# Gated scans, routed window attention and Mamba layers on 64×64 feature maps

A Trainium2 kernel in Tile, and a series of changes to it. Each change is traced through the code, then its result is given.

For each of four batch items, `net_kernel` loads a 256 x 4096 feature map into the SBUF tile `x` and updates it through two attention layers and `mamba_layer`, while `grouped_mamba_layer` writes the result to `out[b]`. An attention layer normalizes, runs gated scans over strips of eight columns, picks four windows per query window with `max_index`, and gathers their keys and values from DRAM. The Mamba layers step through time in chunks of 512 or 1024, carry `halo` and `state` between chunks, and run `tensor_tensor_scan` on VectorE for each of 16 state indices. TensorE does the projections and broadcasts into PSUM tiles, which ScalarE and VectorE read out. Each layer opens its own pools and closes them at its end, and semaphores derived from the recorded accesses of each tile order the engines.

## The inputs

The reference program's inputs, by name, type and shape:

~~~text
x: float32 [4, 256, 64, 64]
L0_conv_w1a: float32 [256, 256]
L0_conv_b1a: float32 [256]
L0_conv_w2a: float32 [256, 256]
L0_conv_b2a: float32 [256]
L0_conv_w1b: float32 [256, 256]
L0_conv_b1b: float32 [256]
L0_conv_w2b: float32 [256, 256]
L0_conv_b2b: float32 [256]
L0_conv_qkv_w: float32 [768, 256]
L0_conv_qkv_b: float32 [768]
L0_conv_wo_w: float32 [256, 256]
L0_conv_wo_b: float32 [256]
L0_conv_lepe_w: float32 [256, 1, 3, 3]
L0_conv_lepe_b: float32 [256]
L1_conv_w1a: float32 [256, 256]
L1_conv_b1a: float32 [256]
L1_conv_w2a: float32 [256, 256]
L1_conv_b2a: float32 [256]
L1_conv_w1b: float32 [256, 256]
L1_conv_b1b: float32 [256]
L1_conv_w2b: float32 [256, 256]
L1_conv_b2b: float32 [256]
L1_conv_qkv_w: float32 [768, 256]
L1_conv_qkv_b: float32 [768]
L1_conv_wo_w: float32 [256, 256]
L1_conv_wo_b: float32 [256]
L1_conv_lepe_w: float32 [256, 1, 3, 3]
L1_conv_lepe_b: float32 [256]
L2_conv_pe: float32 [4096, 256]
L2_conv_order: int32 [4096]
L2_conv_norm_w: float32 [256]
L2_conv_norm_b: float32 [256]
L2_conv_in_proj_w: float32 [1024, 256]
L2_conv_conv_w: float32 [512, 4]
L2_conv_conv_b: float32 [512]
L2_conv_x_proj_w: float32 [48, 512]
L2_conv_dt_proj_w: float32 [512, 16]
L2_conv_dt_proj_b: float32 [512]
L2_conv_A_log: float32 [512, 16]
L2_conv_D: float32 [512]
L2_conv_out_proj_w: float32 [256, 512]
L3_conv_ln_g: float32 [256]
L3_conv_ln_b: float32 [256]
L3_conv_ln1_g: float32 [64]
L3_conv_ln1_b: float32 [64]
L3_conv_in_proj_w: float32 [64, 256]
L3_conv_conv_w: float32 [128, 4]
L3_conv_conv_b: float32 [128]
L3_conv_x_proj_w: float32 [128, 36]
L3_conv_dt_proj_w: float32 [4, 128]
L3_conv_dt_proj_b: float32 [128]
L3_conv_A_log: float32 [128, 16]
L3_conv_Dparam: float32 [128]
L3_conv_out_proj_w: float32 [128, 64]
L3_conv_skip_scale: float32 [1]
L3_conv_fc1_w: float32 [64, 256]
L3_conv_fc1_b: float32 [256]
L3_conv_fc2_w: float32 [256, 64]
L3_conv_fc2_b: float32 [64]
L3_conv_outc_w: float32 [256, 256]
L3_conv_bn_g: float32 [256]
L3_conv_bn_b: float32 [256]
L3_conv_bn_m: float32 [256]
L3_conv_bn_v: float32 [256]
~~~

## The kernel

This version passes the check below.

~~~python
from contextlib import ExitStack
import concourse.bass as bass
import concourse.tile as tile
from concourse import mybir
from concourse.masks import make_identity
from concourse._compat import with_exitstack
F32 = mybir.dt.float32
U32 = mybir.dt.uint32
AF = mybir.ActivationFunctionType
ALU = mybir.AluOpType
AX = mybir.AxisListType
ET = mybir.EngineType
PSUM = bass.MemoryType.PSUM
DRAM = bass.MemoryType.DRAM
P = 128
NB = 4
C = 256
S = 64
T = S * S
NW = 8
NH = 4
TOPK = 4
SCALE = C ** -0.5
DS = 16
NT = 512
W1A, W2A, W1B, W2B, WQ, WK, WV, WO = (i * C for i in range(8))
B1A, B2A, B1B, B2B, BQ, BK, BV, BO, LEPE_B, LEPE_W = 0, 2, 4, 6, 8, 10, 12, 14, 16, 18
ATT_VEC = LEPE_W + 18
M2_NW, M2_NB, M2_CW, M2_CB, M2_DTB, M2_AL, M2_D = 0, 2, 4, 20, 24, 28, 92
M2_VEC = 96
(M3_LG, M3_LB, M3_L1G, M3_L1B, M3_F1B, M3_F2B, M3_CW, M3_CB, M3_DTB, M3_AL, M3_D,
 M3_BG, M3_BB, M3_BM, M3_BV, M3_SK) = (0, 2, 4, 5, 6, 8, 9, 13, 14, 15, 31, 32, 34, 36, 38, 40)
M3_VEC = 41
class Net:
    def __init__(self, tc, ctx):
        self.tc = tc
        self.nc = nc = tc.nc
        self.const = const = ctx.enter_context(tc.tile_pool(name="const", bufs=1))
        self.small = ctx.enter_context(tc.tile_pool(name="small", bufs=2))
        self.ident = const.tile([P, P], F32, name="ident")
        make_identity(nc, self.ident)
        self.one_gn = const.tile([P, P], F32, name="one_gn")
        nc.vector.memset(self.one_gn, 1.0 / (C * S * 2))
        self.one_ln = const.tile([P, P], F32, name="one_ln")
        nc.vector.memset(self.one_ln, 1.0 / C)
        self.one_half = const.tile([P, P], F32, name="one_half")
        nc.vector.memset(self.one_half, 0.0)
        for r in (0, 64):
            nc.vector.memset(self.one_half[r : r + 64, r : r + 64], 1.0 / 64)
        self.eps = const.tile([P, 1], F32, name="eps")
        nc.vector.memset(self.eps, 1e-5)
    def gn_stats(self, x, work, psum, tag="gn_d"):
        nc = self.nc
        s1 = self.small.tile([P, 32], F32, tag="gn_s", name="gn_s1")
        nc.vector.tensor_reduce(
            s1, x.rearrange("p (n g t) -> p g n t", g=32, t=2), AX.XY, ALU.add
        )
        pm = psum.tile([P, NT], F32, tag="mm", name="gn_pm")
        wide = s1.rearrange("p (g o) -> p g o", o=1).to_broadcast([P, 32, 2])
        nc.tensor.matmul(pm[:, 0:S], self.one_gn, wide, start=True, stop=True)
        mean = self.small.tile([P, S], F32, tag="gn_mean", name="gn_mean")
        nc.vector.tensor_copy(mean, pm[:, 0:S])
        pv = psum.tile([P, NT], F32, tag="mm", name="gn_pv")
        n_part = 4
        rows = 2 * S // n_part
        xr = x.rearrange("p (n w) -> p n w", w=S)
        for k in range(n_part):
            d = work.tile([P, rows, S], F32, tag=tag, name="gn_d", bufs=2)
            nc.vector.tensor_tensor(
                d, xr[:, k * rows : (k + 1) * rows, :],
                mean.rearrange("p (o w) -> p o w", o=1).to_broadcast([P, rows, S]),
                ALU.subtract,
            )
            nc.scalar.activation(d, d, AF.Square)
            s2 = self.small.tile([P, 32], F32, tag="gn_s", name="gn_s2")
            nc.vector.tensor_reduce(
                s2, d.rearrange("p n (g t) -> p g n t", t=2), AX.XY, ALU.add
            )
            wide = s2.rearrange("p (g o) -> p g o", o=1).to_broadcast([P, 32, 2])
            nc.tensor.matmul(
                pv[:, 0:S], self.one_gn, wide, start=(k == 0), stop=(k == n_part - 1)
            )
        rstd = self.small.tile([P, S], F32, tag="gn_rstd", name="gn_rstd")
        nc.scalar.activation(rstd, pv[:, 0:S], AF.Sqrt, bias=self.eps)
        nc.vector.reciprocal(rstd, rstd)
        return mean, rstd
    def attention_layer(self, x, w_dram, v_dram, name):
        tc, nc = self.tc, self.nc
        with ExitStack() as ctx:
            wp = ctx.enter_context(tc.tile_pool(name=f"{name}_w", bufs=1))
            wt = wp.tile([P, 2, 8 * C], F32, name="att_w")
            nc.gpsimd.dma_start(wt, w_dram.rearrange("(k p) n -> p k n", p=P))
            vec = wp.tile([P, ATT_VEC], F32, name="att_v")
            nc.gpsimd.dma_start(vec, v_dram)
            half_b2b = wp.tile([P, 2], F32, name="half_b2b")
            nc.vector.tensor_scalar(half_b2b, vec[:, B2B : B2B + 2], 0.5, None, ALU.mult)
            y = wp.tile([P, 2, S, S], F32, name="att_y")
            ywin = wp.tile([P, 2, NW, NW], F32, name="att_ywin")
            self.gated_scan(x, wt, vec, half_b2b, y, ywin, name)
            self.routed_attention(x, wt, vec, y, ywin, name)
    def gated_scan(self, x, wt, vec, half_b2b, y, ywin, name):
        tc, nc = self.tc, self.nc
        with ExitStack() as ctx:
            big = ctx.enter_context(tc.tile_pool(name=f"{name}_a1", bufs=1))
            work = ctx.enter_context(tc.tile_pool(name=f"{name}_a2", bufs=2))
            psum = ctx.enter_context(tc.tile_pool(name=f"{name}_ap", bufs=8, space=PSUM))
            mean, rstd = self.gn_stats(x, work, psum)
            xn = big.tile([P, 2, S, S], F32, name="att_xn")
            xi = x.rearrange("p (c h w) -> p c w h", c=2, w=S)
            for c in range(2):
                for half in range(2):
                    ws = slice(half * 32, half * 32 + 32)
                    nc.vector.tensor_tensor(
                        xn[:, c, ws, :], xi[:, c, ws, :],
                        mean[:, ws].rearrange("p (w o) -> p w o", o=1).to_broadcast([P, 32, S]),
                        ALU.subtract,
                    )
                    nc.gpsimd.tensor_tensor(
                        xn[:, c, ws, :], xn[:, c, ws, :],
                        rstd[:, ws].rearrange("p (w o) -> p w o", o=1).to_broadcast([P, 32, S]),
                        ALU.mult,
                    )
            def conv(dst, w0, src, func, bias, scale=1.0):
                for m in range(2):
                    ps = psum.tile([P, NT], F32, tag="mm", name="conv_ps")
                    for k in range(2):
                        nc.tensor.matmul(
                            ps, wt[:, k, w0 + m * P : w0 + (m + 1) * P], src[:, k, :],
                            start=(k == 0), stop=(k == 1),
                        )
                    nc.scalar.activation(dst[:, m, :], ps, func, bias=bias[:, m : m + 1], scale=scale)
            for wj in range(NW):
                ws = slice(wj * 8, wj * 8 + 8)
                src = xn[:, :, ws, :].rearrange("p c w h -> p c (w h)")
                ha = work.tile([P, 2, NT], F32, name="ha")
                conv(ha, W1A, src, AF.Tanh, vec[:, B1A : B1A + 2])
                hb = work.tile([P, 2, NT], F32, name="hb")
                conv(hb, W1B, src, AF.Tanh, vec[:, B1B : B1B + 2])
                z = work.tile([P, 2, NT], F32, name="z")
                conv(z, W2A, ha, AF.Tanh, vec[:, B2A : B2A + 2])
                f = work.tile([P, 2, NT], F32, name="f")
                conv(f, W2B, hb, AF.Tanh, half_b2b, scale=0.5)
                nc.vector.tensor_scalar(f, f, 0.5, 0.5, ALU.mult, ALU.add)
                nc.vector.scalar_tensor_tensor(z, f, 1.0, z, ALU.subtract, ALU.mult)
                fr = f.rearrange("p c (w h) -> p c w h", h=S)
                nc.gpsimd.memset(fr[:, 0, :, S - 1 : S], 0.0)
                nc.gpsimd.memset(fr[:, 1, :, 0:1], 0.0)
                ys = y[:, :, ws, :].rearrange("p c w h -> p c (w h)")
                nc.vector.tensor_tensor_scan(
                    ys[:, 0, ::-1], f[:, 0, ::-1], z[:, 0, ::-1], 0.0, ALU.mult, ALU.subtract
                )
                nc.vector.tensor_tensor_scan(
                    ys[:, 1, :], f[:, 1, :], z[:, 1, :], 0.0, ALU.mult, ALU.subtract
                )
                for c in range(2):
                    nc.vector.tensor_reduce(
                        ywin[:, c, :, wj],
                        y[:, c, ws, :].rearrange("p j (w i) -> p w j i", i=8),
                        AX.XY, ALU.add,
                    )
    def routed_attention(self, x, wt, vec, y, ywin, name):
        tc, nc = self.tc, self.nc
        with ExitStack() as ctx:
            big = ctx.enter_context(tc.tile_pool(name=f"{name}_b1", bufs=1))
            dram = ctx.enter_context(tc.tile_pool(name=f"{name}_d", bufs=1, space=DRAM))
            kd = dram.tile([NW * NW, P, 2 * 64], F32, name="k_dram")
            vd = dram.tile([NW * NW, 64, C], F32, name="v_dram")
            vimg = big.tile([P, 2, S + 2, S + 2], F32, name="vimg")
            nc.gpsimd.memset(vimg[:, :, 0 : S + 2 : S + 1, :], 0.0)
            nc.gpsimd.memset(vimg[:, :, :, 0 : S + 2 : S + 1], 0.0)
            qbd = []
            for i in range(2):
                t = big.tile([P, 2, NW, NH, 64], F32, name=f"qbd{i}")
                nc.gpsimd.memset(t, 0.0)
                qbd.append(t)
            self.gathered = None
            idx = big.tile([NW * NW, 8], U32, name="idx")
            with tc.tile_pool(name=f"{name}_b2", bufs=2) as work, tc.tile_pool(
                name=f"{name}_bp", bufs=4, space=PSUM
            ) as psum:
                qk = []
                for w0, b0 in ((WQ, BQ), (WK, BK)):
                    m_t = work.tile([P, 2, 64], F32, tag="qkwin", name="qkwin")
                    for m in range(2):
                        ps = psum.tile([P, NT], F32, tag="mm", name="win_ps")
                        for k in range(2):
                            nc.tensor.matmul(
                                ps[:, 0:64], wt[:, k, w0 + m * P : w0 + (m + 1) * P],
                                ywin[:, k].rearrange("p a b -> p (a b)"),
                                start=(k == 0), stop=(k == 1),
                            )
                        nc.scalar.activation(
                            m_t[:, m, :], ps[:, 0:64], AF.Identity,
                            bias=vec[:, b0 + m : b0 + m + 1], scale=1.0 / 64,
                        )
                    qk.append(m_t)
                ps = psum.tile([P, NT], F32, tag="mm", name="logit_ps")
                for m in range(2):
                    nc.tensor.matmul(
                        ps[0:64, 0:64], qk[0][:, m, :], qk[1][:, m, :],
                        start=(m == 0), stop=(m == 1),
                    )
                logit = work.tile([64, 64], F32, name="logit")
                nc.vector.tensor_copy(logit, ps[0:64, 0:64])
                top = work.tile([64, 8], F32, name="top")
                nc.vector.max(top, logit)
                nc.vector.max_index(idx, top, logit)
                for wj in range(NW):
                    ws = slice(wj * 8, wj * 8 + 8)
                    src = y[:, :, ws, :].rearrange("p c w h -> p c (w h)")
                    kst = work.tile([P, NW, 2, 64], F32, name="kst")
                    vst = work.tile([P, 2, NW, 64], F32, name="vst")
                    for m in range(2):
                        for w0, b0 in ((WK, BK), (WV, BV)):
                            ps = psum.tile([P, NT], F32, tag="mm", name="kv_ps")
                            for k in range(2):
                                nc.tensor.matmul(
                                    ps, wt[:, k, w0 + m * P : w0 + (m + 1) * P], src[:, k, :],
                                    start=(k == 0), stop=(k == 1),
                                )
                            by_window = ps.rearrange("p (j w i) -> p w j i", j=8, i=8)
                            bias = vec[:, b0 + m : b0 + m + 1]
                            if w0 == WK:
                                nc.scalar.activation(
                                    kst[:, :, m, :].rearrange("p w (j i) -> p w j i", i=8),
                                    by_window, AF.Identity, bias=bias,
                                )
                            else:
                                nc.scalar.activation(
                                    vst[:, m].rearrange("p w (j i) -> p w j i", i=8),
                                    by_window, AF.Identity, bias=bias,
                                )
                                nc.vector.tensor_scalar(
                                    vimg[:, m, 1 + wj * 8 : 9 + wj * 8, 1 : S + 1],
                                    ps.rearrange("p (w h) -> p w h", h=S),
                                    bias, None, ALU.add,
                                )
                    nc.sync.dma_start(
                        kd.rearrange("(a b) p f -> b p a f", b=NW)[wj],
                        kst.rearrange("p a m t -> p a (m t)"),
                    )
                    vn = work.tile([P, NW // 2, C], F32, name="vn")
                    pt = psum.tile([P, NW // 2, C], F32, tag="vt", name="vt_ps", bufs=2)
                    for a in range(NW // 2):
                        for m in range(2):
                            nc.tensor.transpose(
                                pt[:, a, m * P : (m + 1) * P],
                                vst[:, m, 2 * a : 2 * a + 2, :].rearrange("p a t -> p (a t)"),
                                self.ident,
                            )
                    nc.vector.tensor_copy(vn, pt)
                    vrow = vd.rearrange("(a s b) t c -> b s t a c", s=2, b=NW)
                    for s in range(2):
                        nc.sync.dma_start(vrow[wj, s], vn[s * 64 : s * 64 + 64])
            with tc.tile_pool(name=f"{name}_b3", bufs=2) as work, tc.tile_pool(
                name=f"{name}_b4", bufs=4
            ) as gath, tc.tile_pool(name=f"{name}_bq", bufs=1, space=PSUM) as psum:
                for wj in range(NW):
                    ws = slice(wj * 8, wj * 8 + 8)
                    src = y[:, :, ws, :].rearrange("p c w h -> p c (w h)")
                    q = qbd[wj % 2]
                    for m in range(2):
                        ps = psum.tile([P, NT], F32, tag="mm", name="q_ps")
                        for k in range(2):
                            nc.tensor.matmul(
                                ps, wt[:, k, WQ + m * P : WQ + (m + 1) * P], src[:, k, :],
                                start=(k == 0), stop=(k == 1),
                            )
                        for h in range(NH):
                            rows = slice(h * 32, h * 32 + 32)
                            nc.scalar.activation(
                                q[rows, m, :, h, :].rearrange("p w (j i) -> p w j i", i=8),
                                ps[rows].rearrange("p (j w i) -> p w j i", j=8, i=8),
                                AF.Identity, bias=vec[rows, BQ + m : BQ + m + 1],
                            )
                    lep = work.tile([P, 2, 8, S], F32, name="lep")
                    for m in range(2):
                        for kh in range(3):
                            for kw in range(3):
                                win = vimg[:, m, wj * 8 + kw : wj * 8 + kw + 8, kh : kh + S]
                                tap = LEPE_W + m * 9 + kh * 3 + kw
                                if kh == 0 and kw == 0:
                                    nc.vector.tensor_scalar(
                                        lep[:, m], win, vec[:, tap : tap + 1],
                                        vec[:, LEPE_B + m : LEPE_B + m + 1], ALU.mult, ALU.add,
                                    )
                                else:
                                    nc.vector.scalar_tensor_tensor(
                                        lep[:, m], win, vec[:, tap : tap + 1], lep[:, m],
                                        ALU.mult, ALU.add,
                                    )
                    ost = work.tile([P, 2, 8, S], F32, name="ost")
                    for wi in range(NW):
                        self.window(wi, wj, idx, kd, vd, q, lep, ost, work, gath, psum)
                    for m in range(2):
                        ps = psum.tile([P, NT], F32, tag="mm", name="o_ps")
                        for k in range(2):
                            nc.tensor.matmul(
                                ps, wt[:, k, WO + m * P : WO + (m + 1) * P],
                                ost[:, k].rearrange("p w h -> p (w h)"),
                                start=(k == 0), stop=(k == 1),
                            )
                        xs = x.rearrange("p (c h w) -> p c w h", c=2, w=S)[:, m, ws, :]
                        nc.vector.scalar_tensor_tensor(
                            xs, ps.rearrange("p (w h) -> p w h", h=S),
                            vec[:, BO + m : BO + m + 1], xs, ALU.add, ALU.add,
                        )
    def window(self, wi, wj, idx, kd, vd, q, lep, ost, work, gath, psum):
        nc = self.nc
        p = wi * NW + wj
        kg = gath.tile([P, TOPK, 2, 64], F32, name="kg")
        vg = gath.tile([P, 2, C], F32, name="vg")
        loads, win = nc.values_load_multi_w_load_instructions(
            idx[p : p + 1, 0:TOPK], engines=[ET.SP], min_val=0, max_val=NW * NW - 1
        )
        if self.gathered is not None:
            for load in loads:
                self.tc.add_manual_dep(
                    load.ins, self.gathered.ins.name,
                    mybir.DependencyInfo(mybir.DependencyClass.NoSync, mybir.DependencyReason.DATA),
                    reason="few registers",
                )
        for j in range(TOPK):
            nc.sync.dma_start(
                kg[:, j].rearrange("p m t -> p (m t)"),
                kd[bass.ds(win[j], 1)].rearrange("o p f -> p (o f)"),
            )
            r = (j % 2) * 64
            self.gathered = nc.sync.dma_start(
                vg[r : r + 64, j // 2, :],
                vd[bass.ds(win[j], 1)].rearrange("o t c -> t (o c)"),
            )
        sc = psum.tile([P, 4, 4 * 64], F32, tag="sc", name="sc", bufs=2)
        for i in range(4):
            m, pair = divmod(i, 2)
            nc.tensor.matmul(
                sc[:, i, :],
                q[:, m, wi, 2 * pair : 2 * pair + 2, :].rearrange("p h t -> p (h t)"),
                kg[:, :, m, :],
                start=True, stop=True,
            )
        mx = self.small.tile([P, 4], F32, tag="mx", name="mx")
        nc.vector.tensor_reduce(mx, sc, AX.X, ALU.max)
        nc.vector.tensor_scalar(mx, mx, -SCALE, None, ALU.mult)
        sm = self.small.tile([P, 4], F32, tag="sm", name="sm")
        pr = work.tile([P, 4, 4 * 64], F32, name="pr")
        for i in range(4):
            nc.scalar.activation(
                pr[:, i, :], sc[:, i, :], AF.Exp, bias=mx[:, i : i + 1], scale=SCALE,
                accum_out=sm[:, i : i + 1],
            )
        nc.vector.reciprocal(sm, sm)
        nc.gpsimd.tensor_tensor(
            pr, pr, sm.rearrange("p (a o) -> p a o", o=1).to_broadcast([P, 4, 256]), ALU.mult
        )
        pt = psum.tile([P, 2, 4, P], F32, tag="pt", name="pt_ps")
        for k in range(2):
            for i in range(4):
                nc.tensor.transpose(pt[:, k, i, :], pr[:, i, k * P : (k + 1) * P], self.ident)
        pts = work.tile([P, 2, 4, P], F32, name="pts")
        nc.vector.tensor_copy(pts[:, 0], pt[:, 0])
        nc.scalar.activation(pts[:, 1], pt[:, 1], AF.Copy)
        ov = psum.tile([P, 2, 4 * 64], F32, tag="ov", name="ov_ps")
        for m in range(2):
            for k in range(2):
                nc.tensor.matmul(
                    ov[:, m, :], vg[:, k, m * P : (m + 1) * P],
                    pts[:, k, 2 * m : 2 * m + 2, :].rearrange("p i t -> p (i t)"),
                    start=(k == 0), stop=(k == 1),
                )
        for h in range(NH):
            rows = slice(h * 32, h * 32 + 32)
            hs = slice(wi * 8, wi * 8 + 8)
            nc.vector.tensor_tensor(
                ost[rows, :, :, hs],
                ov[rows, :, h * 64 : (h + 1) * 64].rearrange("p m (j i) -> p m j i", i=8),
                lep[rows, :, :, hs], ALU.add,
            )
    def norm_chunk(self, x, t0, mean, rstd, pe, xn, gain, shift, work, psum):
        nc = self.nc
        rows = NT // S
        xc = x.rearrange("p (c h w) -> p c h w", c=2, w=S)[:, :, t0 // S : t0 // S + rows, :]
        g = work.tile([P, 2, rows, S], F32, tag="ln_g", name="ln_g")
        for src, stat, op in ((xc, mean, ALU.subtract), (g, rstd, ALU.mult)):
            nc.vector.tensor_tensor(
                g, src,
                stat.rearrange("p (a b w) -> p a b w", a=1, b=1).to_broadcast([P, 2, rows, S]), op,
            )
        g = g.rearrange("p c h w -> p c (h w)")
        if pe is not None:
            nc.vector.tensor_tensor(g, g, pe, ALU.add)
        self.layer_norm(g, self.one_ln, xn, gain, shift, work, psum)
    def layer_norm(self, g, ones, xn, gain, shift, work, psum):
        nc = self.nc
        n = g.shape[1]
        pm = psum.tile([P, NT], F32, tag="mm", name="ln_pm")
        for c in range(n):
            nc.tensor.matmul(pm, ones, g[:, c, :], start=(c == 0), stop=(c == n - 1))
        wide = pm.rearrange("p (o t) -> p o t", o=1).to_broadcast([P, n, NT])
        nc.vector.tensor_tensor(g, g, wide, ALU.subtract)
        sq = work.tile([P, n, NT], F32, tag="ln_sq", name="ln_sq")
        nc.scalar.activation(sq, g, AF.Square)
        pv = psum.tile([P, NT], F32, tag="mm", name="ln_pv")
        for c in range(n):
            nc.tensor.matmul(pv, ones, sq[:, c, :], start=(c == 0), stop=(c == n - 1))
        rs = work.tile([P, NT], F32, tag="ln_rs", name="ln_rs")
        nc.scalar.activation(rs, pv, AF.Sqrt, bias=self.eps)
        nc.vector.reciprocal(rs, rs)
        nc.vector.tensor_tensor(
            g, g, rs.rearrange("p (o t) -> p o t", o=1).to_broadcast([P, n, NT]), ALU.mult
        )
        for c in range(n):
            nc.vector.tensor_scalar(
                xn[:, c, :], g[:, c, :], gain[:, c : c + 1], shift[:, c : c + 1],
                ALU.mult, ALU.add,
            )
    def softplus(self, out, v, e, u):
        nc = self.nc
        nc.scalar.activation(e, v, AF.Abs)
        nc.scalar.activation(e, e, AF.Exp, scale=-1.0)
        nc.scalar.activation(u, e, AF.Ln, bias=1.0)
        nc.vector.scalar_tensor_tensor(v, v, 0.0, u, ALU.max, ALU.add)
        nc.vector.tensor_scalar(u, e, 1.0, -1.0, ALU.add, ALU.add)
        nc.vector.tensor_tensor(e, e, u, ALU.subtract)
        nc.vector.tensor_tensor(out, v, e, ALU.add)
    def mamba_layer(self, x, pe_dram, w_in, w_x, w_dt, w_out, v_dram):
        tc, nc = self.tc, self.nc
        ND = 4
        with ExitStack() as ctx:
            wp = ctx.enter_context(tc.tile_pool(name="m2_w", bufs=1))
            work = ctx.enter_context(tc.tile_pool(name="m2_a", bufs=1))
            loop = ctx.enter_context(tc.tile_pool(name="m2_b", bufs=2))
            psum = ctx.enter_context(tc.tile_pool(name="m2_p", bufs=2, space=PSUM))
            psy = ctx.enter_context(tc.tile_pool(name="m2_y", bufs=1, space=PSUM))
            win = wp.tile([P, 2, 8 * P], F32, name="m2_win")
            nc.gpsimd.dma_start(win, w_in.rearrange("(k p) n -> p k n", p=P))
            wx = wp.tile([P, ND, 48], F32, name="m2_wx")
            nc.gpsimd.dma_start(wx, w_x.rearrange("(k p) n -> p k n", p=P))
            wdt = wp.tile([16, ND * P], F32, name="m2_wdt")
            nc.gpsimd.dma_start(wdt, w_dt)
            wout = wp.tile([P, ND, C], F32, name="m2_wout")
            nc.gpsimd.dma_start(wout, w_out.rearrange("(k p) n -> p k n", p=P))
            vec = wp.tile([P, M2_VEC], F32, name="m2_v")
            nc.gpsimd.dma_start(vec, v_dram)
            a_neg = wp.tile([P, ND * DS], F32, name="m2_a")
            nc.scalar.activation(a_neg, vec[:, M2_AL : M2_AL + ND * DS], AF.Exp)
            nc.vector.tensor_scalar(a_neg, a_neg, -1.0, None, ALU.mult)
            halo = wp.tile([P, ND, 3], F32, name="m2_halo")
            nc.vector.memset(halo, 0.0)
            state = wp.tile([P, DS, ND], F32, name="m2_state")
            nc.vector.memset(state, 0.0)
            mean, rstd = self.gn_stats(x, loop, psum, tag="m2_da")
            pe_c = pe_dram.rearrange("(c p) t -> p c t", p=P)
            for t0 in range(0, T, NT):
                pe = loop.tile([P, 2, NT], F32, name="m2_pe")
                nc.sync.dma_start(pe, pe_c[:, :, t0 : t0 + NT])
                xn = work.tile([P, 2, NT], F32, name="m2_xn")
                self.norm_chunk(
                    x, t0, mean, rstd, pe, xn, vec[:, M2_NW : M2_NW + 2],
                    vec[:, M2_NB : M2_NB + 2], work, psum,
                )
                xi = work.tile([P, ND, NT + 3], F32, name="m2_xi")
                zs = work.tile([P, ND, NT], F32, name="m2_zs", bufs=2)
                nc.gpsimd.tensor_copy(xi[:, :, 0:3], halo)
                for m in range(2 * ND):
                    ps = psum.tile([P, NT], F32, tag="mm", name="in_ps")
                    for k in range(2):
                        nc.tensor.matmul(
                            ps, win[:, k, m * P : (m + 1) * P], xn[:, k, :],
                            start=(k == 0), stop=(k == 1),
                        )
                    if m < ND:
                        nc.scalar.activation(xi[:, m, 3:], ps, AF.Copy)
                    else:
                        nc.scalar.activation(zs[:, m - ND, :], ps, AF.Silu)
                nc.gpsimd.tensor_copy(halo, xi[:, :, NT:])
                u = work.tile([P, ND, NT], F32, name="m2_u", bufs=2)
                for d in range(ND):
                    w = vec[:, M2_CW + d * 4 : M2_CW + d * 4 + 4]
                    nc.vector.tensor_scalar(
                        u[:, d, :], xi[:, d, 0:NT], w[:, 0:1],
                        vec[:, M2_CB + d : M2_CB + d + 1], ALU.mult, ALU.add,
                    )
                    for j in range(1, 4):
                        nc.vector.scalar_tensor_tensor(
                            u[:, d, :], xi[:, d, j : j + NT], w[:, j : j + 1], u[:, d, :],
                            ALU.mult, ALU.add,
                        )
                nc.scalar.activation(u, u, AF.Silu)
                ps = psum.tile([P, NT], F32, tag="mm", name="x_ps")
                for d in range(ND):
                    nc.tensor.matmul(
                        ps[0:48, :], wx[:, d, :], u[:, d, :], start=(d == 0), stop=(d == ND - 1)
                    )
                dbl = work.tile([48, NT], F32, name="m2_dbl", bufs=2)
                nc.scalar.activation(dbl, ps[0:48, :], AF.Copy)
                dv = work.tile([P, ND, NT], F32, name="m2_dv")
                for d in range(ND):
                    ps = psum.tile([P, NT], F32, tag="mm", name="dt_ps")
                    nc.tensor.matmul(
                        ps, wdt[:, d * P : (d + 1) * P], dbl[0:16, :], start=True, stop=True
                    )
                    nc.scalar.activation(
                        dv[:, d, :], ps, AF.Identity, bias=vec[:, M2_DTB + d : M2_DTB + d + 1]
                    )
                delta = work.tile([P, ND, NT], F32, name="m2_delta", bufs=2)
                du = work.tile([P, ND, NT], F32, name="m2_du")
                self.softplus(delta, dv, delta, du)
                nc.vector.tensor_tensor(du, delta, u, ALU.mult)
                py = [psy.tile([P, NT], F32, tag=f"y{d}", name=f"m2_y{d}") for d in range(ND)]
                for n in range(DS):
                    pb = psum.tile([P, NT], F32, tag="bc", name="pb")
                    nc.tensor.matmul(
                        pb, self.ident[0:48, 16 + n : 17 + n].to_broadcast([48, P]), dbl,
                        start=True, stop=True,
                    )
                    pc = psum.tile([P, NT], F32, tag="bc", name="pc")
                    nc.tensor.matmul(
                        pc, self.ident[0:48, 32 + n : 33 + n].to_broadcast([48, P]), dbl,
                        start=True, stop=True,
                    )
                    cb = loop.tile([P, NT], F32, name="m2_cb")
                    nc.scalar.activation(cb, pc, AF.Copy)
                    da = loop.tile([P, ND, NT], F32, name="m2_da")
                    for d in range(ND):
                        nc.scalar.activation(
                            da[:, d, :], delta[:, d, :], AF.Exp,
                            scale=a_neg[:, d * DS + n : d * DS + n + 1],
                        )
                    db = loop.tile([P, ND, NT], F32, name="m2_db")
                    nc.vector.tensor_tensor(
                        db, du, pb.rearrange("p (o t) -> p o t", o=1).to_broadcast([P, ND, NT]),
                        ALU.mult,
                    )
                    h = loop.tile([P, ND, NT], F32, name="m2_h")
                    for d in range(ND):
                        nc.vector.tensor_tensor_scan(
                            h[:, d, :], da[:, d, :], db[:, d, :], state[:, n, d : d + 1],
                            ALU.mult, ALU.add,
                        )
                    nc.gpsimd.tensor_copy(state[:, n, :], h[:, :, NT - 1])
                    wide = cb.rearrange("p (o t) -> p o t", o=1).to_broadcast([P, 2, NT])
                    nc.vector.tensor_tensor(db[:, 0:2, :], h[:, 0:2, :], wide, ALU.mult)
                    nc.gpsimd.tensor_tensor(db[:, 2:4, :], h[:, 2:4, :], wide, ALU.mult)
                    for d in range(ND):
                        nc.tensor.matmul(
                            py[d], self.ident, db[:, d, :], start=(n == 0), stop=(n == DS - 1)
                        )
                for d in range(ND):
                    nc.vector.scalar_tensor_tensor(
                        u[:, d, :], u[:, d, :], vec[:, M2_D + d : M2_D + d + 1], py[d],
                        ALU.mult, ALU.add,
                    )
                nc.gpsimd.tensor_tensor(u, u, zs, ALU.mult)
                for m in range(2):
                    ps = psum.tile([P, NT], F32, tag="mm", name="out_ps")
                    for d in range(ND):
                        nc.tensor.matmul(
                            ps, wout[:, d, m * P : (m + 1) * P], u[:, d, :],
                            start=(d == 0), stop=(d == ND - 1),
                        )
                    xs = x[:, m * T + t0 : m * T + t0 + NT]
                    nc.vector.tensor_tensor(xs, ps, xs, ALU.add)
    def grouped_mamba_layer(self, x, ws_dram, outc_dram, v_dram, out_b):
        tc, nc = self.tc, self.nc
        NC = 2 * NT
        w_in, w_x, w_dt, w_out, w_f1, w_f2 = ws_dram
        with ExitStack() as ctx:
            wp = ctx.enter_context(tc.tile_pool(name="m3_w", bufs=1))
            work = ctx.enter_context(tc.tile_pool(name="m3_a", bufs=1))
            loop = ctx.enter_context(tc.tile_pool(name="m3_b", bufs=2))
            psum = ctx.enter_context(tc.tile_pool(name="m3_p", bufs=4, space=PSUM))
            psb = ctx.enter_context(tc.tile_pool(name="m3_q", bufs=1, space=PSUM))
            win = wp.tile([P, 2, 2 * P], F32, name="m3_win")
            wf1 = wp.tile([P, 2, 2 * P], F32, name="m3_wf1")
            wout = wp.tile([P, 2, P], F32, name="m3_wout")
            wf2 = wp.tile([P, 2, 2, P], F32, name="m3_wf2")
            for t in (win, wf1, wout, wf2):
                nc.gpsimd.memset(t, 0.0)
            for g in range(2):
                r = slice(g * 64, g * 64 + 64)
                nc.gpsimd.dma_start(win[r, g, :], w_in)
                nc.gpsimd.dma_start(wf1[r, g, :], w_f1)
                nc.gpsimd.dma_start(wout[:, g, r], w_out)
                nc.gpsimd.dma_start(wf2[:, g, :, r], w_f2.rearrange("(k p) n -> p k n", p=P))
            wx = wp.tile([P, 36], F32, name="m3_wx")
            nc.gpsimd.dma_start(wx, w_x)
            wdt = wp.tile([4, P], F32, name="m3_wdt")
            nc.gpsimd.dma_start(wdt, w_dt)
            woc = wp.tile([P, 2, C], F32, name="m3_woc")
            nc.gpsimd.dma_start(woc, outc_dram.rearrange("(k p) n -> p k n", p=P))
            vec = wp.tile([P, M3_VEC], F32, name="m3_v")
            nc.gpsimd.dma_start(vec, v_dram)
            a_neg = wp.tile([P, DS], F32, name="m3_a")
            nc.scalar.activation(a_neg, vec[:, M3_AL : M3_AL + DS], AF.Exp)
            nc.vector.tensor_scalar(a_neg, a_neg, -1.0, None, ALU.mult)
            bns = wp.tile([P, 2], F32, name="m3_bns")
            nc.scalar.activation(bns, vec[:, M3_BV : M3_BV + 2], AF.Sqrt, bias=self.eps)
            nc.vector.reciprocal(bns, bns)
            nc.vector.tensor_tensor(bns, bns, vec[:, M3_BG : M3_BG + 2], ALU.mult)
            bnb = wp.tile([P, 2], F32, name="m3_bnb")
            nc.vector.tensor_tensor(bnb, bns, vec[:, M3_BM : M3_BM + 2], ALU.mult)
            nc.vector.tensor_tensor(bnb, vec[:, M3_BB : M3_BB + 2], bnb, ALU.subtract)
            halo = wp.tile([P, 4, 3], F32, name="m3_halo")
            nc.vector.memset(halo, 0.0)
            state = wp.tile([P, 4, DS], F32, name="m3_state")
            nc.vector.memset(state, 0.0)
            mean, rstd = self.gn_stats(x, loop, psum)
            for t0 in range(0, T, NC):
                xn = work.tile([P, 2, NC], F32, name="m3_xn", bufs=2)
                for s in (0, NT):
                    self.norm_chunk(
                        x, t0 + s, mean, rstd, None, xn[:, :, s : s + NT],
                        vec[:, M3_LG : M3_LG + 2], vec[:, M3_LB : M3_LB + 2], work, psum,
                    )
                xo = work.tile([P, 2, NC], F32, name="m3_xo")
                for c in range(2):
                    yg = work.tile([P, 2, NC], F32, name="m3_yg")
                    for g in range(2):
                        self.group_scan(
                            xn[:, c, :], yg[:, g, :], g, halo[:, 2 * c + g, :],
                            state[:, 2 * c + g, :], a_neg, win, wx, wdt, vec, work, loop,
                            psum, psb,
                        )
                    nc.gpsimd.tensor_scalar(
                        xo[:, c, :], xn[:, c, :], vec[:, M3_SK : M3_SK + 1],
                        vec[:, M3_F2B : M3_F2B + 1], ALU.mult, ALU.add,
                    )
                    for s in (0, NT):
                        ss = slice(s, s + NT)
                        ps = psum.tile([P, NT], F32, tag="mm", name="m_ps")
                        for g in range(2):
                            nc.tensor.matmul(
                                ps, wout[:, g, :], yg[:, g, ss], start=(g == 0), stop=(g == 1)
                            )
                        m1 = work.tile([P, 1, NT], F32, name="m3_m1", bufs=2)
                        nc.scalar.activation(m1[:, 0, :], ps, AF.Copy)
                        m2 = work.tile([P, 1, NT], F32, name="m3_m2", bufs=2)
                        self.layer_norm(
                            m1, self.one_half, m2, vec[:, M3_L1G : M3_L1G + 1],
                            vec[:, M3_L1B : M3_L1B + 1], work, psum,
                        )
                        hid = work.tile([P, 2, 2, NT], F32, name="m3_hid")
                        for g in range(2):
                            for f in range(2):
                                ps = psum.tile([P, NT], F32, tag="mm", name="f1_ps")
                                nc.tensor.matmul(
                                    ps, wf1[:, g, f * P : (f + 1) * P], m2[:, 0, :],
                                    start=True, stop=True,
                                )
                                nc.scalar.activation(
                                    hid[:, g, f, :], ps, AF.Gelu,
                                    bias=vec[:, M3_F1B + f : M3_F1B + f + 1],
                                )
                        ps = psum.tile([P, NT], F32, tag="mm", name="f2_ps")
                        for i in range(4):
                            g, f = divmod(i, 2)
                            nc.tensor.matmul(
                                ps, wf2[:, g, f, :], hid[:, g, f, :], start=(i == 0), stop=(i == 3)
                            )
                        nc.vector.tensor_tensor(xo[:, c, ss], ps, xo[:, c, ss], ALU.add)
                for m in range(2):
                    for s in (0, NT):
                        ps = psum.tile([P, NT], F32, tag="mm", name="oc_ps")
                        for k in range(2):
                            nc.tensor.matmul(
                                ps, woc[:, k, m * P : (m + 1) * P], xo[:, k, s : s + NT],
                                start=(k == 0), stop=(k == 1),
                            )
                        yo = work.tile([P, NT], F32, name="m3_yo", bufs=2)
                        nc.scalar.activation(
                            yo, ps, AF.Silu, bias=bnb[:, m : m + 1], scale=bns[:, m : m + 1]
                        )
                        xs = x[:, m * T + t0 + s : m * T + t0 + s + NT]
                        nc.vector.tensor_tensor(yo, xs, yo, ALU.add)
                        nc.sync.dma_start(
                            out_b[m * P : (m + 1) * P, t0 + s : t0 + s + NT], yo
                        )
    def group_scan(self, xn, yg, g, halo, state, a_neg, win, wx, wdt, vec, work, loop, psum, psb):
        nc = self.nc
        NC = 2 * NT
        xi = work.tile([P, NC + 3], F32, name="m3_xi")
        zs = work.tile([P, NC], F32, name="m3_zs", bufs=2)
        nc.gpsimd.tensor_copy(xi[:, 0:3], halo)
        for m in range(2):
            for s in (0, NT):
                ps = psum.tile([P, NT], F32, tag="mm", name="in_ps")
                nc.tensor.matmul(
                    ps, win[:, g, m * P : (m + 1) * P], xn[:, s : s + NT], start=True, stop=True
                )
                if m == 0:
                    nc.scalar.activation(xi[:, 3 + s : 3 + s + NT], ps, AF.Copy)
                else:
                    nc.scalar.activation(zs[:, s : s + NT], ps, AF.Silu)
        nc.gpsimd.tensor_copy(halo, xi[:, NC:])
        u = work.tile([P, NC], F32, name="m3_u", bufs=2)
        w = vec[:, M3_CW : M3_CW + 4]
        nc.vector.tensor_scalar(
            u, xi[:, 0:NC], w[:, 0:1], vec[:, M3_CB : M3_CB + 1], ALU.mult, ALU.add
        )
        for j in range(1, 4):
            nc.vector.scalar_tensor_tensor(
                u, xi[:, j : j + NC], w[:, j : j + 1], u, ALU.mult, ALU.add
            )
        nc.scalar.activation(u, u, AF.Silu)
        dbl = work.tile([36, NC], F32, name="m3_dbl", bufs=2)
        dv = work.tile([P, NC], F32, name="m3_dv")
        for s in (0, NT):
            ps = psum.tile([P, NT], F32, tag="mm", name="x_ps")
            nc.tensor.matmul(ps[0:36, :], wx, u[:, s : s + NT], start=True, stop=True)
            nc.scalar.activation(dbl[:, s : s + NT], ps[0:36, :], AF.Copy)
            ps = psum.tile([P, NT], F32, tag="mm", name="dt_ps")
            nc.tensor.matmul(ps, wdt, dbl[0:4, s : s + NT], start=True, stop=True)
            nc.scalar.activation(
                dv[:, s : s + NT], ps, AF.Identity, bias=vec[:, M3_DTB : M3_DTB + 1]
            )
        delta = work.tile([P, NC], F32, name="m3_delta", bufs=2)
        du = work.tile([P, NC], F32, name="m3_du", bufs=2)
        self.softplus(delta, dv, delta, du)
        nc.vector.tensor_tensor(du, delta, u, ALU.mult)
        for n in range(DS):
            bc = []
            for i, row in enumerate((4 + n, 20 + n)):
                pb = psb.tile([P, NC], F32, tag=f"bc{i}", name=f"pbc{i}")
                for s in (0, NT):
                    nc.tensor.matmul(
                        pb[:, s : s + NT], self.ident[0:36, row : row + 1].to_broadcast([36, P]),
                        dbl[:, s : s + NT], start=True, stop=True,
                    )
                bc.append(pb)
            da = loop.tile([P, NC], F32, name="m3_da")
            nc.scalar.activation(da, delta, AF.Exp, scale=a_neg[:, n : n + 1])
            db = loop.tile([P, NC], F32, name="m3_db")
            nc.vector.tensor_tensor(db, du, bc[0], ALU.mult)
            h = loop.tile([P, NC], F32, name="m3_h")
            nc.vector.tensor_tensor_scan(
                h, da, db, state[:, n : n + 1], ALU.mult, ALU.add
            )
            nc.scalar.activation(state[:, n : n + 1], h[:, NC - 1 : NC], AF.Copy)
            if n == 0:
                nc.vector.tensor_tensor(yg, h, bc[1], ALU.mult)
            else:
                hc = loop.tile([P, NC], F32, name="m3_hc")
                nc.vector.tensor_tensor(hc, h, bc[1], ALU.mult)
                nc.gpsimd.tensor_tensor(yg, yg, hc, ALU.add)
        nc.vector.scalar_tensor_tensor(
            yg, u, vec[:, M3_D : M3_D + 1], yg, ALU.mult, ALU.add
        )
        nc.gpsimd.tensor_tensor(yg, yg, zs, ALU.mult)
@with_exitstack
def net_kernel(ctx, tc, a, out):
    net = Net(tc, ctx)
    nc = tc.nc
    xp = ctx.enter_context(tc.tile_pool(name="x", bufs=1))
    x_dram = a["x"]
    for b in range(NB):
        x = xp.tile([P, 2 * T], F32, name="x")
        for c in range(2):
            nc.sync.dma_start(x[:, c * T : (c + 1) * T], x_dram[b, c * P : (c + 1) * P, :])
        for i in range(2):
            net.attention_layer(x, a[f"l{i}_w"], a[f"l{i}_v"], f"att{i}")
        net.mamba_layer(x, a["pe"], a["m2_in"], a["m2_x"], a["m2_dt"], a["m2_out"], a["m2_v"])
        net.grouped_mamba_layer(
            x, [a[f"m3_{k}"] for k in ("in", "x", "dt", "out", "f1", "f2")], a["m3_oc"],
            a["m3_v"], out[b],
        )
def _layout(inputs):
    import numpy as np
    f = {k: np.asarray(v) for k, v in inputs.items()}
    def cols(v):
        v = v.reshape(-1, P, *v.shape[1:])
        return np.moveaxis(v, 0, 1).reshape(P, -1)
    def twice(v):
        return np.concatenate([v, v]).reshape(P, 1)
    a = {"x": f["x"].reshape(NB, C, T)}
    for i in range(2):
        g = {k[len("L0_conv_"):]: v for k, v in f.items() if k.startswith(f"L{i}_conv_")}
        a[f"l{i}_w"] = np.concatenate(
            [g[k].T for k in ("w1a", "w2a", "w1b", "w2b", "qkv_w", "wo_w")], axis=1
        )
        a[f"l{i}_v"] = np.concatenate(
            [cols(g[k]) for k in ("b1a", "b2a", "b1b", "b2b", "qkv_b", "wo_b", "lepe_b")]
            + [cols(g["lepe_w"].reshape(C, 9))], axis=1,
        )
    g = {k[len("L2_conv_"):]: v for k, v in f.items() if k.startswith("L2_conv_")}
    a["pe"] = g["pe"].T
    a["m2_in"], a["m2_x"] = g["in_proj_w"].T, g["x_proj_w"].T
    a["m2_dt"], a["m2_out"] = g["dt_proj_w"].T, g["out_proj_w"].T
    a["m2_v"] = np.concatenate(
        [cols(g[k]) for k in ("norm_w", "norm_b", "conv_w", "conv_b", "dt_proj_b", "A_log", "D")],
        axis=1,
    )
    g = {k[len("L3_conv_"):]: v for k, v in f.items() if k.startswith("L3_conv_")}
    a["m3_in"], a["m3_x"], a["m3_dt"] = g["in_proj_w"], g["x_proj_w"], g["dt_proj_w"]
    a["m3_out"], a["m3_f1"], a["m3_f2"] = g["out_proj_w"], g["fc1_w"], g["fc2_w"]
    a["m3_oc"] = g["outc_w"].reshape(C, 64, 4).transpose(2, 1, 0).reshape(C, C)
    a["m3_v"] = np.concatenate(
        [cols(g["ln_g"]), cols(g["ln_b"]), twice(g["ln1_g"]), twice(g["ln1_b"]),
         cols(g["fc1_b"]), twice(g["fc2_b"]), g["conv_w"], cols(g["conv_b"]),
         cols(g["dt_proj_b"]), g["A_log"], cols(g["Dparam"])]
        + [cols(g[k]) for k in ("bn_g", "bn_b", "bn_m", "bn_v")]
        + [np.broadcast_to(g["skip_scale"].reshape(1, 1), (P, 1))], axis=1,
    )
    return {k: np.ascontiguousarray(v) for k, v in a.items()}
def kernel(**inputs):
    import concourse.bacc as _bacc
    import concourse.tile as _tile
    from concourse import mybir as _mybir
    from concourse.bass_utils import run_bass_kernel_spmd as _run
    nc = _bacc.Bacc("TRN2", target_bir_lowering=False, num_devices=1)
    arrays, args = {}, {}
    for name, v in _layout(inputs).items():
        arrays[f"in_{name}_dram"] = v
        args[name] = nc.dram_tensor(
            f"in_{name}_dram", v.shape, _mybir.dt.from_np(v.dtype), kind="ExternalInput"
        ).ap()
    out = nc.dram_tensor("out_0_dram", (NB, C, T), F32, kind="ExternalOutput").ap()
    with _tile.TileContext(nc) as tc:
        net_kernel(tc, args, out)
    r = _run(nc, [arrays], core_ids=[0])
    return r.results[0]["out_0_dram"].reshape(NB, C, S, S)
~~~

## The check

Each version is built for the chip and then run in the instruction-level simulator with its race detector on. The run must end, and the outputs must be finite and agree with the reference within bounds. A version can fail by a data race (a PSUM bank conflict among them), a semaphore race, a deadlock, NaN or inf, wrong values, a read of memory that it has not written, or a refusal by the build. The simulator fills memory that was never written with NaN and refuses most reads of bytes that still belong to an earlier tile. Tile gives a tile its slot at its first write; tiles of one tag take their slots in the order in which the code first writes them, while other ready work may be reordered; a deadlock over slots is found when the kernel is built.

## Change 1, to the kernel above

~~~diff
--- before.py
+++ after.py
@@ -423,9 +423,16 @@
         nc.vector.tensor_scalar(u, e, 1.0, -1.0, ALU.add, ALU.add)
         nc.vector.tensor_tensor(e, e, u, ALU.subtract)
         nc.vector.tensor_tensor(out, v, e, ALU.add)
+    def spread(self, out, table, col):
+        for i in range(table.shape[1]):
+            self.nc.tensor.transpose(
+                out[:, i * P : (i + 1) * P], table[:, i, col : col + 1].to_broadcast([P, P]),
+                self.ident,
+            )
     def mamba_layer(self, x, pe_dram, w_in, w_x, w_dt, w_out, v_dram):
         tc, nc = self.tc, self.nc
         ND = 4
+        NTB = NT // P
         with ExitStack() as ctx:
             wp = ctx.enter_context(tc.tile_pool(name="m2_w", bufs=1))
             work = ctx.enter_context(tc.tile_pool(name="m2_a", bufs=1))
@@ -487,18 +494,27 @@
                             ALU.mult, ALU.add,
                         )
                 nc.scalar.activation(u, u, AF.Silu)
-                ps = psum.tile([P, NT], F32, tag="mm", name="x_ps")
-                for d in range(ND):
-                    nc.tensor.matmul(
-                        ps[0:48, :], wx[:, d, :], u[:, d, :], start=(d == 0), stop=(d == ND - 1)
-                    )
-                dbl = work.tile([48, NT], F32, name="m2_dbl", bufs=2)
-                nc.scalar.activation(dbl, ps[0:48, :], AF.Copy)
+                ps = psum.tile([P, NTB, 48], F32, tag="mm", name="x_ps")
+                for i in range(NTB):
+                    for d in range(ND):
+                        nc.tensor.matmul(
+                            ps[:, i, :], u[:, d, i * P : (i + 1) * P], wx[:, d, :],
+                            start=(d == 0), stop=(d == ND - 1),
+                        )
+                dbl = work.tile([P, NTB, 48], F32, name="m2_dbl", bufs=2)
+                nc.scalar.activation(dbl, ps, AF.Copy)
+                ps = psum.tile([P, NT], F32, tag="mm", name="dtt_ps")
+                for i in range(NTB):
+                    nc.tensor.transpose(
+                        ps[0:16, i * P : (i + 1) * P], dbl[:, i, 0:16], self.ident
+                    )
+                dt = work.tile([16, NT], F32, name="m2_dt")
+                nc.scalar.activation(dt, ps[0:16, :], AF.Copy)
                 dv = work.tile([P, ND, NT], F32, name="m2_dv")
                 for d in range(ND):
                     ps = psum.tile([P, NT], F32, tag="mm", name="dt_ps")
                     nc.tensor.matmul(
-                        ps, wdt[:, d * P : (d + 1) * P], dbl[0:16, :], start=True, stop=True
+                        ps, wdt[:, d * P : (d + 1) * P], dt, start=True, stop=True
                     )
                     nc.scalar.activation(
                         dv[:, d, :], ps, AF.Identity, bias=vec[:, M2_DTB + d : M2_DTB + d + 1]
@@ -510,15 +526,9 @@
                 py = [psy.tile([P, NT], F32, tag=f"y{d}", name=f"m2_y{d}") for d in range(ND)]
                 for n in range(DS):
                     pb = psum.tile([P, NT], F32, tag="bc", name="pb")
-                    nc.tensor.matmul(
-                        pb, self.ident[0:48, 16 + n : 17 + n].to_broadcast([48, P]), dbl,
-                        start=True, stop=True,
-                    )
+                    self.spread(pb, dbl, 16 + n)
                     pc = psum.tile([P, NT], F32, tag="bc", name="pc")
-                    nc.tensor.matmul(
-                        pc, self.ident[0:48, 32 + n : 33 + n].to_broadcast([48, P]), dbl,
-                        start=True, stop=True,
-                    )
+                    self.spread(pc, dbl, 32 + n)
                     cb = loop.tile([P, NT], F32, name="m2_cb")
                     nc.scalar.activation(cb, pc, AF.Copy)
                     da = loop.tile([P, ND, NT], F32, name="m2_da")
~~~

In `mamba_layer` the x projection now puts time steps on partitions in `dbl`, a transposed copy `dt` feeds the `wdt` matmul, and a new `spread` fills `pb` and `pc` by transposes. Two things are to be checked: whether each block of `x_ps` keeps its finished sum while the bank's other groups start, and whether `spread` gives every partition the requested column of `dbl` in time order.

`x_ps` is `[P, NTB, 48]` with `NTB` = 4, so a partition holds 4 x 48 x 4 = 768 bytes, inside one 2 KiB bank. Block `i` gets its four matmuls, from `start=(d == 0)` to `stop=(d == ND - 1)`, before the loop reaches the next block, and the matmuls into this bank of the tile keep that order in TensorE's queue. The Trainium skill's page "PSUM — Partial Sum Buffer" states that PSUM writes land in issue order and that a starting matmul clears the bank's written bits, not its data. A finished block has no further add to receive, and the 48-column ranges are disjoint. All four sums stand when `nc.scalar.activation(dbl, ps, AF.Copy)` reads them.

The stationary operand `u[:, d, i * P : (i + 1) * P]` puts time i*128+t on row t of block `i`. `spread` repeats one column across 128 columns and transposes it, so every partition holds that row's value at column i*128+t. Four blocks fill the 512 columns of `pb` and `pc`, and columns 16 to 47 lie inside the 48. The transposes of `dbl[:, i, 0:16]` give `dt` 16 rows by 512 times, which matches the 16 rows of `wdt`.

Verdict: it passes the check.

Result: the version passed the check.

## Change 2, to the kernel above

~~~diff
--- before.py
+++ after.py
@@ -449,7 +449,7 @@
             nc.vector.memset(halo, 0.0)
             state = wp.tile([P, DS, ND], F32, name="m2_state")
             nc.vector.memset(state, 0.0)
-            mean, rstd = self.gn_stats(x, loop, psum, tag="m2_da")
+            mean, rstd = self.gn_stats(x, loop, psum)
             pe_c = pe_dram.rearrange("(c p) t -> p c t", p=P)
             for t0 in range(0, T, NT):
                 pe = loop.tile([P, 2, NT], F32, name="m2_pe")
~~~

The call of `gn_stats` in `mamba_layer` no longer passes `tag="m2_da"`, so its `d` tiles take the default tag `gn_d` in the pool `loop`. Two things are to be checked: whether all tags of the pools open during `mamba_layer` fit together in an SBUF partition, and whether each `d` tile in `gn_stats` is fully read before its slot is written again.

The pool `loop` has `bufs=2`. Per partition, `m2_pe` takes 4 KiB, `m2_cb` 2 KiB, and `m2_da`, `m2_db` and `m2_h` 8 KiB each. A `d` tile is `[P, rows, S]` with `rows` = 32, so 32 x 64 x 4 = 8 KiB, and under `gn_d` it has slots of its own. The pool needs 2 x 38 = 76 KiB.

Beside it stand `x` with 32 KiB, `m2_w` with about 15.7 KiB, `m2_a` with about 90 KiB, and `const` and `small` with about 3.3 KiB, together just over 141 KiB. The Trainium skill's page "SBUF — State Buffer" gives about 208 KiB usable per partition on trn2. Less than 67 KiB is left, so the 76 KiB do not fit.

The slot order in `gn_stats` is sound. With two slots and `n_part = 4`, chunk `k + 2` takes the slot of chunk `k`, whose release depends on all its accessors, including the `Square` and the `tensor_reduce` into `s2`. The pool `m2_b` still cannot be placed, so the kernel is not built.

Verdict: the build refuses it.

Result: the version was refused by the build.

~~~text
ValueError: Not enough space for pool "m2_b" with 76 kb per partition, max_allocated=0 in MemoryType.SB. There was 66.6875 kb per partition left
  Pool allocated at kernel.py:432
  line 819, in kernel: net_kernel(tc, args, out)
~~~

## Change 3, on top of change 1

~~~diff
--- before.py
+++ after.py
@@ -713,14 +713,23 @@
                 u, xi[:, j : j + NC], w[:, j : j + 1], u, ALU.mult, ALU.add
             )
         nc.scalar.activation(u, u, AF.Silu)
-        dbl = work.tile([36, NC], F32, name="m3_dbl", bufs=2)
+        NTB = NC // P
+        dbl = work.tile([P, NTB, 36], F32, name="m3_dbl", bufs=2)
+        ps = psum.tile([P, NTB, 36], F32, tag="mm", name="x_ps")
+        for i in range(NTB):
+            nc.tensor.matmul(ps[:, i, :], u[:, i * P : (i + 1) * P], wx, start=True, stop=True)
+        nc.scalar.activation(dbl, ps, AF.Copy)
+        dt = work.tile([4, NC], F32, name="m3_dt")
         dv = work.tile([P, NC], F32, name="m3_dv")
         for s in (0, NT):
-            ps = psum.tile([P, NT], F32, tag="mm", name="x_ps")
-            nc.tensor.matmul(ps[0:36, :], wx, u[:, s : s + NT], start=True, stop=True)
-            nc.scalar.activation(dbl[:, s : s + NT], ps[0:36, :], AF.Copy)
+            ps = psum.tile([P, NT], F32, tag="mm", name="dtt_ps")
+            for i in range(NT // P):
+                nc.tensor.transpose(
+                    ps[0:4, i * P : (i + 1) * P], dbl[:, s // P + i, 0:4], self.ident
+                )
+            nc.scalar.activation(dt[:, s : s + NT], ps[0:4, :], AF.Copy)
             ps = psum.tile([P, NT], F32, tag="mm", name="dt_ps")
-            nc.tensor.matmul(ps, wdt, dbl[0:4, s : s + NT], start=True, stop=True)
+            nc.tensor.matmul(ps, wdt, dt[:, s : s + NT], start=True, stop=True)
             nc.scalar.activation(
                 dv[:, s : s + NT], ps, AF.Identity, bias=vec[:, M3_DTB : M3_DTB + 1]
             )
@@ -730,13 +739,9 @@
         nc.vector.tensor_tensor(du, delta, u, ALU.mult)
         for n in range(DS):
             bc = []
-            for i, row in enumerate((4 + n, 20 + n)):
+            for i, col in enumerate((4 + n, 20 + n)):
                 pb = psb.tile([P, NC], F32, tag=f"bc{i}", name=f"pbc{i}")
-                for s in (0, NT):
-                    nc.tensor.matmul(
-                        pb[:, s : s + NT], self.ident[0:36, row : row + 1].to_broadcast([36, P]),
-                        dbl[:, s : s + NT], start=True, stop=True,
-                    )
+                self.spread(pb, dbl, col)
                 bc.append(pb)
             da = loop.tile([P, NC], F32, name="m3_da")
             nc.scalar.activation(da, delta, AF.Exp, scale=a_neg[:, n : n + 1])
~~~

In `group_scan` the x projection now puts time steps on partitions in `dbl`, transposes its first four columns into `dt` for the `wdt` matmul, and fills both `pb` tiles through `spread`. Two things are to be checked: whether the eight `start=True` matmuls into `x_ps` leave one another's blocks intact, and whether the blocks of `dbl` land in `dt` and `pb` at their own time steps.

`x_ps` is `[P, NTB, 36]` with `NTB` = 1024 / 128 = 8, so a partition holds 8 x 36 x 4 = 1152 bytes in one bank. Each of the eight matmuls contracts all 128 channels at once and is a complete group, `start=True, stop=True`, on its own 36 columns. The Trainium skill's page "PSUM — Partial Sum Buffer" states that a start clears written bits over the bank and leaves the data. No block receives a second matmul, so a cleared bit changes no sum, and `nc.scalar.activation(dbl, ps, AF.Copy)` copies eight intact blocks.

Row t of block `i` is time i*128+t, from `u[:, i * P : (i + 1) * P]`. For `s` = 0 the index `s // P + i` runs over blocks 0 to 3, and for `s` = 512 over 4 to 7; each set fills `dt[:, s : s + NT]` in order. `spread` loops over `table.shape[1]` = 8 and writes block `i` to columns i*128 onward of `pb`. Each write is 512 bytes, so four fill a bank and none crosses into the next. Columns 4 to 35 exist in `dbl`.

Verdict: it passes the check.

Result: the version passed the check.
